# A change to a kernel

A Trainium2 kernel in Tile for eight cores. Each change is traced through the code before it is run; then its result is given, and at the end why.

## The inputs

From the reference program:

~~~python
kernel_name = 'mk_hybrid_d1_jaxref_r8_71bbf6'
~~~

The reference program's inputs, by name, type and shape, before any split over the cores:

~~~text
L0_attn_a_in_features: bfloat16 [8, 512, 128]
L0_attn_a_w_q: bfloat16 [1024, 128]
L0_attn_a_w_k: bfloat16 [1024, 128]
L0_attn_a_w_v: bfloat16 [1024, 128]
L0_attn_a_w_o: bfloat16 [128, 1024]
L0_attn_b_Wq: bfloat16 [16, 128, 64]
L0_attn_b_Wk: bfloat16 [16, 128, 64]
L0_attn_b_Wv: bfloat16 [16, 128, 64]
L0_attn_b_Wo: bfloat16 [1024, 128]
L0_attn_b_gamma: bfloat16 [128]
L0_attn_b_beta: bfloat16 [128]
L0_ffn_Win: bfloat16 [128, 64]
L0_ffn_bin_: bfloat16 [64]
L0_ffn_W1: bfloat16 [64, 16]
L0_ffn_b1: bfloat16 [64, 16]
L0_ffn_W2: bfloat16 [64, 16]
L0_ffn_b2: bfloat16 [64]
L0_ffn_Wout: bfloat16 [64, 128]
L0_ffn_bout: bfloat16 [128]
~~~

## The kernel

This version passes the check below.

~~~python
import heapq
from concourse import bass, mybir
F32 = mybir.dt.float32
BF16 = mybir.dt.bfloat16
ACT = mybir.ActivationFunctionType
ALU = mybir.AluOpType
ENG = mybir.EngineType
AX = mybir.AxisListType.X
def input_shard_spec():
    cores = ("core_a", "core_b", "hbm")
    return {
        "L0_attn_a_in_features": (cores, None, None),
        "L0_attn_b_Wq": (cores, None, None),
        "L0_attn_b_Wk": (cores, None, None),
    }
PE_COL = 0.55
LAT = {"PE": 190, "DVE": 130, "ACT": 150, "POOL": 170, "DMA": 0}
def c_pe(cols, n=1):
    return {"PE": max(cols * PE_COL, 27.0 * n)}
def dve_ps(n):
    return 66 + n / 0.96
def act_ps(n):
    return 51 + 0.833 * n
class Op:
    __slots__ = ("cost", "fn", "reads", "writes", "take", "give", "bias", "deps", "succ", "prio", "eng", "end", "idx", "start", "after", "name", "ready0")
    def __init__(self, name, cost, fn, reads, writes, take, give, bias, ready0):
        self.name, self.cost, self.fn, self.reads, self.writes = name, cost, fn, reads, writes
        self.take, self.give, self.bias, self.ready0 = take, give, bias, ready0
        self.deps, self.succ, self.after = set(), [], set()
class Plan:
    def __init__(self):
        self.ops = []
    def op(self, name, cost, fn, r=(), w=(), take=None, give=None, bias=0.0, ready=0.0):
        o = Op(name, cost, fn, tuple(r), tuple(w), take, give, bias, ready)
        self.ops.append(o)
        return o
    def schedule(self, slots, caps):
        last_w, readers = {}, {}
        for i, o in enumerate(self.ops):
            o.idx = i
            for k in o.reads:
                if k in last_w:
                    o.deps.add(last_w[k])
                readers.setdefault(k, []).append(o)
            for k in o.writes:
                if k in last_w:
                    o.deps.add(last_w[k])
                for q in readers.pop(k, ()):
                    if q is not o:
                        o.deps.add(q)
                last_w[k] = o
            o.deps.discard(o)
            for d in o.deps:
                d.succ.append(o)
        for o in reversed(self.ops):
            c = min(o.cost.values())
            o.prio = c + max([s.prio + 160 for s in o.succ], default=0.0)
        free = {kind: [(0.0, s) for s in ids] for kind, ids in slots.items()}
        last_give = {}
        held, place = {}, {}
        count = {}
        tfree = {"PE": 0.0, "DVE": 0.0, "ACT": 0.0, "POOL": 0.0, "DMA": 0.0}
        pend = {o.idx: len(o.deps) for o in self.ops}
        avail = [o for o in self.ops if not o.deps]
        order = []
        left = len(self.ops)
        while left:
            best = None
            for o in avail:
                base = o.ready0
                slot = None
                if o.take:
                    tag, kind = o.take
                    cap = caps.get(tag.split(".")[0])
                    if not free[kind] or (cap and count.get(tag.split(".")[0], 0) >= cap):
                        continue
                    slot = min(free[kind])
                    base = max(base, slot[0])
                for e, c in o.cost.items():
                    t = base
                    for d in o.deps:
                        lat = 0 if (d.eng == e and e in ("PE", "POOL")) else LAT[d.eng]
                        if d.end + lat > t:
                            t = d.end + lat
                    t = max(t, tfree[e])
                    key = (t, -(o.prio - o.bias), t + c)
                    if best is None or key < best[0]:
                        best = (key, o, e, c, slot, t)
            assert best is not None, ("stuck", [o.name for o in avail][:20], held)
            _, o, e, c, slot, t = best
            o.start, o.end, o.eng = t, t + c, e
            tfree[e] = t + c
            if o.take:
                tag, kind = o.take
                free[kind].remove(slot)
                held[tag] = (kind, slot[1])
                place[tag] = slot[1]
                if slot[1] in last_give:
                    o.after.add(last_give[slot[1]])
                g = tag.split(".")[0]
                count[g] = count.get(g, 0) + 1
            if o.give:
                kind, s = held.pop(o.give)
                free[kind].append((o.end + 60, s))
                last_give[s] = o
                count[o.give.split(".")[0]] -= 1
            order.append((t, o, e))
            avail.remove(o)
            left -= 1
            for s in o.succ:
                pend[s.idx] -= 1
                if not pend[s.idx]:
                    avail.append(s)
        return order, place, max(o.end for o in self.ops)
    def emission(self, order):
        queues = {e: [] for e in ("DMA", "ACT", "DVE", "POOL", "PE")}
        n = 0
        for _, o, e in order:
            queues[e].append(o)
            n += 1
        done, pos, out = set(), {e: 0 for e in queues}, []
        while len(out) < n:
            for e, q in queues.items():
                if pos[e] < len(q) and all(d.idx in done for d in q[pos[e]].deps | q[pos[e]].after):
                    o = q[pos[e]]
                    pos[e] += 1
                    done.add(o.idx)
                    out.append(o)
                    break
            else:
                raise AssertionError("no order")
        return out
class Slots:
    def __init__(self):
        self.tiles, self.place = {}, {}
    def __call__(self, tag):
        return self.tiles[self.place[tag]]
def kernel(tc, ins, outs):
    nc = tc.nc
    x_in = ins["L0_attn_a_in_features"]
    out = outs[0]
    plan, ps = Plan(), Slots()
    op = plan.op
    V, A, G, T = nc.vector, nc.scalar, nc.gpsimd, nc.tensor
    with (
        tc.sbuf_pool(name="const", bufs=1) as cp,
        tc.psum_pool(name="ps", bufs=1) as pp,
    ):
        def sb(name, shape, dt=BF16):
            return cp.tile(shape, dt, name=name)
        for i in range(2):
            ps.tiles["S%d" % i] = pp.tile([128, 1024], F32, name="psS%d" % i)
        for i in range(4):
            ps.tiles["M%d" % i] = pp.tile([128, 512], F32, name="psM%d" % i)
        ff = lambda n: ins["L0_ffn_" + n]
        x0 = sb("x0", [128, 4, 128])
        wqa, wka, wva = (sb(n, [128, 8, 128]) for n in ("wqa", "wka", "wva"))
        woa = sb("woa", [128, 1024])
        wqb, wkb = sb("wqb", [128, 2, 64]), sb("wkb", [128, 2, 64])
        win1, w1bc = sb("win1", [128, 64]), sb("w1bc", [128, 1024])
        wout = sb("wout", [128, 128])
        w2, b1row, win0 = sb("w2", [128, 8]), sb("b1row", [1, 1024]), sb("win0", [128, 64])
        binrow, b2, bout = sb("binrow", [1, 64]), sb("b2", [128, 1]), sb("bout", [1, 128])
        wvb, wob = sb("wvb", [128, 16, 64]), sb("wob", [128, 8, 128])
        gam, bet = sb("gam", [128, 128]), sb("bet", [128, 128])
        sy, sc = nc.sync.dma_start, nc.scalar.dma_start
        sy(out=x0[:], in_=x_in[0].rearrange("(t p) d -> p t d", p=128))
        sc(out=wqa[:], in_=ins["L0_attn_a_w_q"][:, :].rearrange("(p c) i -> p c i", p=128))
        sy(out=wka[:], in_=ins["L0_attn_a_w_k"][:, :].rearrange("(p c) i -> p c i", p=128))
        sc(out=woa[:], in_=ins["L0_attn_a_w_o"][:, :])
        sy(out=wva[:], in_=ins["L0_attn_a_w_v"][:, :].rearrange("(p c) i -> p c i", p=128))
        sy(out=wqb[:], in_=ins["L0_attn_b_Wq"][:, :, :].rearrange("h d e -> d h e"))
        sy(out=wkb[:], in_=ins["L0_attn_b_Wk"][:, :, :].rearrange("h d e -> d h e"))
        sy(out=w1bc[:], in_=ff("W1")[:, :].rearrange("m h -> (m h)").partition_broadcast(128))
        sy(out=win1[:], in_=ff("Win")[:, :])
        sy(out=win0[:], in_=ff("Win")[0, :].partition_broadcast(128))
        sy(out=binrow[:], in_=ff("bin_")[:].unsqueeze(0))
        sy(out=b1row[:], in_=ff("b1")[:, :].rearrange("m h -> (m h)").unsqueeze(0))
        sy(out=w2[:], in_=ff("W2")[:, :].rearrange("m (k c) -> (m k) c", k=2))
        for k in range(2):
            sy(out=wout[k::2, :], in_=ff("Wout")[:, :])
        for k in range(2):
            sy(out=b2[k::2, :], in_=ff("b2")[:].unsqueeze(1))
        sy(out=bout[:], in_=ff("bout")[:].unsqueeze(0))
        sy(out=wvb[:], in_=ins["L0_attn_b_Wv"][:, :, :].rearrange("h d e -> d h e"))
        sy(out=wob[:], in_=ins["L0_attn_b_Wo"][:, :].rearrange("(c p) d -> p c d", p=128))
        sy(out=bet[:], in_=ins["L0_attn_b_beta"][:].partition_broadcast(128))
        sy(out=gam[:], in_=ins["L0_attn_b_gamma"][:].partition_broadcast(128))
        nc.scalar.preload_act_table_set("natural_log_exp_and_others")
        ident = sb("ident", [128, 128])
        dummy = sb("dummy", [128, 512])
        epst = sb("epst", [128, 2], F32)
        vb = sb("vb", [128, 4, 132])
        va = sb("va", [128, 4, 16, 65])
        one1 = sb("one1", [1, 128])
        V.memset(dummy[:], 0.0)
        V.memset(ident[:], 1.0)
        G.affine_select(ident[:], ident[:], pattern=[[1, 128]], compare_op=ALU.is_equal, fill=0.0, base=0, channel_multiplier=-1)
        V.memset(epst[:, 0:1], 1e-5)
        V.memset(epst[:, 1:2], 1e-3)
        V.memset(vb[:, :, 128:129], 1.0)
        V.memset(va[:, :, :, 64:65], 1.0)
        V.memset(one1[:], 1.0)
        xnT1, tq = sb("xnT1", [128, 512]), sb("tq", [128, 512])
        x1, x2, x3 = (sb(n, [128, 4, 128], F32) for n in ("x1", "x2", "x3"))
        x4 = sb("x4", [128, 4, 128])
        lsum = sb("lsum", [128, 68], F32)
        xn3 = sb("xn3", [128, 4, 128])
        xnT2, xnT3, xnT4 = (sb(n, [128, 512]) for n in ("xnT2", "xnT3", "xnT4"))
        x2b = sb("x2b", [128, 4, 128], F32)
        ah = sb("ah", [128, 16, 128])
        amat, bmat = sb("amat", [128, 128]), sb("bmat", [128, 128])
        woT = sb("woT", [128, 8, 128])
        w2o, winc = sb("w2o", [128, 8, 128]), sb("winc", [128, 8, 64, 2])
        cb = sb("cb", [128, 128], F32)
        wind = sb("wind", [128, 64])
        w2s, g0 = sb("w2s", [128, 8], F32), sb("g0", [128, 128])
        def cols(t):
            return slice(t * 128, t * 128 + 128)
        def bf(tag, n):
            return ps(tag)[:, 0 : (n + 1) // 2].bitcast(BF16)
        def evac(name, tag, dst, src, n, r, w, bias=0.0, give=True, eng=("DVE", "ACT"), half=False):
            cost = {}
            if "DVE" in eng:
                cost["DVE"] = dve_ps(n / 2 if half else n)
            if "ACT" in eng:
                cost["ACT"] = act_ps(n)
            op(name, cost, lambda e: (V.tensor_copy if e == "DVE" else A.copy)(dst(), src()), r, w, give=tag if give else None, bias=bias)
        def ln(name, x, xk, ts, which=0, bias=0.0, bf_src=False, xn=None, xnT=None, one=False):
            n = len(ts)
            st, mv = sb("st_" + name, [128, n, 6], F32), sb("mv_" + name, [128, n, 2], F32)
            lg, rs = sb("lg_" + name, [128, n], F32), sb("rs_" + name, [128, n], F32)
            k = lambda s: s + "_" + name
            for j, t in enumerate(ts):
                op(k("stats"), {"DVE": 202}, lambda e, j=j, t=t: V.bn_stats(st[:, j, :], x[:, t, :]), [xk(t)], [k("st%d" % j)], bias=bias, ready=2450 if bf_src else 0)
                op(k("aggr"), {"DVE": 75}, lambda e, j=j: V.bn_aggr(mv[:, j, :], st[:, j, :]), [k("st%d" % j)], [k("mv%d" % j)], bias=bias)
            op(k("ln"), {"ACT": 188}, lambda e: A.activation(lg[:], mv[:, :, 1], ACT.Ln, bias=epst[:, which : which + 1]), [k("mv%d" % j) for j in range(n)], [k("lg")], bias=bias)
            op(k("rs"), {"ACT": 95}, lambda e: A.activation(rs[:], lg[:], ACT.Exp, scale=-0.5), [k("lg")], [k("rs")], bias=bias)
            if xnT is None:
                return mv, rs
            if xn is None:
                xn = sb("xn_" + name, [128, 4, 128])
            f0 = 0
            if one:
                f0 = 1
                for t in ts:
                    G.memset(xn[:, t, 0:1], 1.0)
            tag = "mm." + k("pt")
            for j, t in enumerate(ts):
                op(k("xn"), {"DVE": 225 if bf_src else 257}, lambda e, j=j, t=t: V.tensor_scalar(xn[:, t, f0:], x[:, t, f0:], mv[:, j, 0:1], rs[:, j : j + 1], ALU.subtract, ALU.mult),
                   [xk(t), k("mv%d" % j), k("rs")], [k("xn%d" % t)], bias=bias)
            for j, t in enumerate(ts):
                op(k("tr"), c_pe(128), lambda e, j=j, t=t: T.transpose(bf(tag, n * 128)[:, cols(j)], xn[:, t, :], ident[:]), [k("xn%d" % t)] + [k("pt0")] * (j > 0), [k("pt%d" % j)], take=(tag, "M") if j == 0 else None, bias=bias)
            evac(k("xnT"), tag, lambda: xnT[:, ts[0] * 128 : (ts[-1] + 1) * 128], lambda: bf(tag, n * 128), n * 128, [k("pt%d" % j) for j in range(n)], [k("xnT%d" % t) for t in ts], bias=bias, half=True)
        def fold_a():
            def f(e):
                for c in range(8):
                    T.matmul(ps("mm.pa")[:, :128], lhsT=wqa[:, c, :], rhs=wka[:, c, :], start=c == 0, stop=c == 7)
            op("pa", c_pe(1024), f, [], ["pa"], take=("mm.pa", "M"), ready=4300)
            evac("amat", "mm.pa", lambda: amat[:], lambda: ps("mm.pa")[:, :128], 128, ["pa"], ["amat"])
        def fold_v():
            wov = woa[:].rearrange("o (p c) -> o p c", c=8)
            def f(e):
                for c in range(8):
                    T.transpose(bf("mm.pw", 1024)[:, cols(c)], wov[:, :, c], ident[:])
            op("pw", c_pe(1024), f, [], ["pw"], take=("mm.pw", "M"), ready=5200)
            evac("woT", "mm.pw", lambda: woT[:].rearrange("p c j -> p (c j)"), lambda: bf("mm.pw", 1024), 1024, ["pw"], ["woT"], half=True)
            def f2(e):
                for c in range(8):
                    T.matmul(ps("mm.pb")[:, :128], lhsT=wva[:, c, :], rhs=woT[:, c, :], start=c == 0, stop=c == 7)
            op("pb", c_pe(1024), f2, ["woT"], ["pb"], take=("mm.pb", "M"), ready=6000)
            evac("bmat", "mm.pb", lambda: bmat[:], lambda: ps("mm.pb")[:, :128], 128, ["pb"], ["bmat"])
        def fold_b(bias):
            ahm = sb("ahm", [128, 2, 128])
            for src, nme in ((wqb, "wqT"), (wkb, "wkT")):
                dst = sb(nme, [128, 128])
                tag = "mm." + nme
                op("tr_" + nme, c_pe(128), lambda e, tag=tag, src=src: T.transpose(bf(tag, 128), src[:].rearrange("p h e -> p (h e)"), ident[:]), [], ["p" + nme], take=(tag, "M"), bias=bias, ready=7600)
                evac(nme, tag, lambda dst=dst: dst[:], lambda tag=tag: bf(tag, 128), 128, ["p" + nme], [nme], bias=bias, half=True)
                if nme == "wqT":
                    wqT = dst
                else:
                    wkT = dst
            for h in range(2):
                r = slice(64 * h, 64 * h + 64)
                tag = "mm.pah%d" % h
                op("pah", c_pe(128), lambda e, r=r, tag=tag: T.matmul(ps(tag)[:, :128], lhsT=wqT[r, :], rhs=wkT[r, :], start=True, stop=True), ["wqT", "wkT"], ["pah%d" % h], take=(tag, "M"), bias=bias)
                evac("ahm", tag, lambda h=h: ahm[:, h, :], lambda tag=tag: ps(tag)[:, :128], 128, ["pah%d" % h], ["ahm%d" % h], bias=bias)
            def f(e):
                with tc.collective(replica_groups=[list(range(8))], shared_outs=[ah[:]], sems=1) as cc:
                    (recv,) = cc.sems
                    cc.remote_dma_broadcast_einops(ah[:].rearrange("p (r h) j -> p r (h j)", r=8), ahm[:].rearrange("p h j -> p (h j)"), remote_sem=recv, repeat="R p f -> S p R f")
                    cc.wait_inc(recv, 16, acquire=[ah[:]])
            op("send_ah", {"POOL": 500}, f, ["ahm0", "ahm1"], ["ahs"], bias=bias)
            op("recv_ah", {"DMA": 2300}, lambda e: None, ["ahs"], ["ah"], bias=bias)
        def ffn_weights(bias):
            rd = 9000
            op("wind", {"DVE": 100}, lambda e: V.tensor_tensor(wind[:], win1[:], win0[:], ALU.subtract), [], ["wind"], bias=bias, ready=rd)
            op("wind0", {"DVE": 80}, lambda e: V.tensor_copy(wind[0:1, :], binrow[:]), ["wind"], ["wind"], bias=bias, ready=rd + 500)
            op("winc", {"POOL": 2330}, lambda e: G.tensor_tensor(winc[:], wind[:].unsqueeze(1).unsqueeze(3).to_broadcast([128, 8, 64, 2]), w1bc[:].rearrange("p (m k c) -> p c m k", k=2, c=8), ALU.mult), ["wind"], ["winc"], bias=bias)
            op("winc0", {"DVE": 1140}, lambda e: V.tensor_tensor(winc[0:1], winc[0:1], b1row[:].rearrange("p (m k c) -> p c m k", k=2, c=8), ALU.add), ["winc"], ["winc"], bias=bias)
            op("w2s", {"DVE": 70}, lambda e: V.tensor_copy(w2s[:], w2[:]), [], ["w2s"], bias=bias, ready=rd + 1500)
            op("w2o", {"POOL": 1850}, lambda e: G.tensor_tensor(w2o[:], wout[:].unsqueeze(1).to_broadcast([128, 8, 128]), w2s[:].unsqueeze(2).to_broadcast([128, 8, 128]), ALU.mult), ["w2s"], ["w2o"], bias=bias, ready=rd + 2500)
            op("g0", {"DVE": 135}, lambda e: V.tensor_scalar(g0[:], b2[:].to_broadcast([128, 128]), 0.5, None, ALU.mult), [], ["g0"], bias=bias, ready=rd + 5000)
            def f(e):
                T.matmul(ps("mm.pcb")[:, :128], lhsT=g0[:], rhs=wout[:], start=True, stop=False)
                T.matmul(ps("mm.pcb")[:, :128], lhsT=one1[:], rhs=bout[:], start=False, stop=True)
            op("pcb", c_pe(256), f, ["g0"], ["pcb"], take=("mm.pcb", "M"), bias=bias)
            evac("cb", "mm.pcb", lambda: cb[:], lambda: ps("mm.pcb")[:, :128], 128, ["pcb"], ["cb"], bias=bias)
        def ffn(name, x, xk, xnT, xnk, t, dst, dk, bias=0.0):
            k = lambda s: s + "_" + name
            xc, h = sb("xc_" + name, [128, 128], F32), sb("h_" + name, [128, 8, 128])
            op(k("xc"), {"POOL": 409}, lambda e: G.tensor_tensor(xc[:], x[:, t, :], cb[:], ALU.add), [xk, "cb"], [k("xc")], bias=bias + 600)
            tu = "S." + k("u")
            u = lambda: ps(tu)[:].rearrange("p (c q) -> p c q", q=128)
            def fu(e, cs):
                for c in cs:
                    T.matmul(u()[:, c, :], lhsT=winc[:, c].rearrange("p m k -> p (m k)"), rhs=xnT[:, cols(t)], start=True, stop=True)
            def f2(e):
                for c in range(8):
                    T.matmul(ps("mm." + k("pf"))[:, :128], lhsT=h[:, c, :], rhs=w2o[:, c, :], start=c == 0, stop=c == 7)
            hv = lambda c0, c1: h[:, c0:c1, :].rearrange("p c q -> p (c q)")
            op(k("u0"), c_pe(512), lambda e: fu(e, range(4)), [xnk, "winc"], [k("u0")], take=(tu, "S"), bias=bias)
            op(k("u1"), c_pe(512), lambda e: fu(e, range(4, 8)), [xnk, "winc", k("u0")], [k("u1")], bias=bias)
            op(k("h0"), {"DVE": 602}, lambda e: V.tensor_scalar(hv(0, 4), ps(tu)[:, 0:512], 0.0, None, ALU.max), [k("u0")], [k("h0")], bias=bias)
            op(k("h1"), {"ACT": 478}, lambda e: A.activation(hv(4, 8), ps(tu)[:, 512:1024], ACT.Relu), [k("u1"), k("h0")], [k("h1")], give=tu, bias=bias)
            op(k("pf"), c_pe(1024), f2, [k("h0"), k("h1"), "w2o"], [k("pf")], take=("mm." + k("pf"), "M"), bias=bias)
            op(k("dst"), {"DVE": 200}, lambda e: V.tensor_tensor(dst[:, t, :], ps("mm." + k("pf"))[:, :128], xc[:], ALU.add), [k("pf"), k("xc")], [dk], give="mm." + k("pf"), bias=bias)
        def proj_a(ts):
            n = len(ts)
            cs = slice(ts[0] * 128, (ts[-1] + 1) * 128)
            xk = ["xnT%d_l1_%d" % (t, ts[0]) for t in ts]
            q, v = "mm.ptq%d" % ts[0], "mm.pvb%d" % ts[0]
            op("ptq", c_pe(n * 128), lambda e: T.matmul(ps(q)[:, : n * 128], lhsT=amat[:], rhs=xnT1[:, cs], start=True, stop=True), xk + ["amat"], [q], take=(q, "M"))
            evac("tq", q, lambda: tq[:, cs], lambda: ps(q)[:, : n * 128], n * 128, [q], ["tq%d" % t for t in ts])
            def f(e):
                for j, t in enumerate(ts):
                    T.matmul(ps(v)[:, cols(j)], lhsT=xnT1[:, cols(t)], rhs=bmat[:], start=True, stop=True)
            op("pvb", c_pe(n * 128), f, xk + ["bmat"], [v], take=(v, "M"))
            evac("vb", v, lambda: vb[:, ts[0] : ts[0] + n, 0:128], lambda: ps(v)[:, : n * 128].rearrange("p (t j) -> p t j", j=128), n * 128, [v], ["vb%d" % t for t in ts])
        def attn_a(t, bias):
            w = (t + 1) * 128
            ts_, tp = "S.a%d" % t, "pv.a%d" % t
            pe = sb("pea_%d" % t, [128, 4, 128])
            l1 = ["xnT%d_l1_%d" % (kt, 2 * (kt // 2)) for kt in range(t + 1)]
            def f(e):
                for kt in range(t + 1):
                    T.matmul(ps(ts_)[:, cols(kt)], lhsT=xnT1[:, cols(kt)], rhs=tq[:, cols(t)], start=True, stop=True)
            def f2(e):
                for kt in range(t + 1):
                    T.matmul(ps(tp)[:, 0:129], lhsT=pe[:, kt, :], rhs=vb[:, kt, 0:129], start=kt == 0, stop=kt == t)
            k = lambda s: "%sa%d" % (s, t)
            op(k("s"), c_pe(w), f, l1 + ["tq%d" % t], [k("s")], take=(ts_, "S"), bias=bias)
            op(k("exp"), {"ACT": act_ps(w)}, lambda e: A.activation(pe[:, 0 : t + 1, :].rearrange("p a q -> p (a q)"), ps(ts_)[:, :w], ACT.Exp, scale=1.0 / 32.0), [k("s")], [k("pe")], give=ts_, bias=bias)
            op(k("mask"), {"POOL": 238}, lambda e: G.affine_select(pe[:, t, :], pe[:, t, :], pattern=[[1, 128]], compare_op=ALU.is_ge, fill=0.0, base=0, channel_multiplier=-1), [k("pe")], [k("pe")], bias=bias)
            op(k("pv"), c_pe((t + 1) * 129), f2, [k("pe")] + ["vb%d" % kt for kt in range(t + 1)], [k("pv")], take=(tp, "M"), bias=bias)
            op(k("rcp"), {"DVE": 71}, lambda e: V.reciprocal(lsum[:, 64 + t : 65 + t], ps(tp)[:, 128:129]), [k("pv")], [k("rcp")], bias=bias)
            op(k("x1"), {"DVE": 263}, lambda e: V.scalar_tensor_tensor(x1[:, t, :], ps(tp)[:, 0:128], lsum[:, 64 + t : 65 + t], x0[:, t, :], ALU.mult, ALU.add), [k("rcp")], ["x1_%d" % t], give=tp, bias=bias)
        thb = [sb("th%d" % t, [128, 16, 128]) for t in range(4)]
        def proj_b(t, bias):
            xk = "xnT%d_l3_%d" % (t, t)
            op("x2b%d" % t, {"POOL": 381}, lambda e: G.tensor_tensor(x2b[:, t, :], x2[:, t, :], bet[:], ALU.add), ["x2_%d" % t], ["x2b%d" % t], bias=bias + 6000)
            th = thb[t]
            for q4 in range(4):
                tag = "mm.th%d_%d" % (t, q4)
                def f(e, q4=q4, tag=tag):
                    for c in range(4):
                        T.matmul(ps(tag)[:, cols(c)], lhsT=ah[:, q4 * 4 + c, :], rhs=xnT3[:, cols(t)], start=True, stop=True)
                op("pth", c_pe(512), f, [xk, "ah"], [tag], take=(tag, "M"), bias=bias)
                evac("th", tag, lambda q4=q4: th[:, q4 * 4 : q4 * 4 + 4, :].rearrange("p h q -> p (h q)"), lambda tag=tag: ps(tag)[:], 512, [tag], ["th%d_%d" % (t, q4)], bias=bias)
            for hf in range(2):
                tag = "mm.va%d_%d" % (t, hf)
                op("pva", c_pe(512), lambda e, hf=hf, tag=tag: T.matmul(ps(tag)[:], lhsT=xnT3[:, cols(t)], rhs=wvb[:, hf * 8 : hf * 8 + 8, :].rearrange("p h e -> p (h e)"), start=True, stop=True), [xk], [tag], take=(tag, "M"), bias=bias)
                evac("va", tag, lambda hf=hf: va[:, t, hf * 8 : hf * 8 + 8, 0:64], lambda tag=tag: ps(tag)[:].rearrange("p (h e) -> p h e", e=64), 512, [tag], ["va%d_%d" % (t, hf)], bias=bias)
        PVG = [(0, 6), (6, 12), (12, 16)]
        def attn_b(t, bias):
            th = thb[t]
            blocks = [(q4, kt) for q4 in range(4) for kt in range(t, -1, -1)]
            pexp = sb("pexp%d" % t, [128, 4 * (t + 1), 512])
            loc = {}
            for b0 in range(0, len(blocks), 2):
                tag = "S.b%d_%d" % (t, b0)
                def f(e, b0=b0, tag=tag):
                    for u in range(2):
                        q4, kt = blocks[b0 + u]
                        T.matmul(ps(tag)[:, u * 512 : u * 512 + 512], lhsT=xnT3[:, cols(kt)], rhs=th[:, q4 * 4 : q4 * 4 + 4, :].rearrange("p h q -> p (h q)"), start=True, stop=True)
                bl = blocks[b0 : b0 + 2]
                op("s" + tag, c_pe(1024), f, ["th%d_%d" % (t, q4) for q4, _ in bl] + ["xnT%d_l3_%d" % (kt, kt) for _, kt in bl], [tag], take=(tag, "S"), bias=bias)
                op("e" + tag, {"ACT": 904}, lambda e, b0=b0, tag=tag: A.activation(pexp[:, b0 : b0 + 2, :].rearrange("p a q -> p (a q)"), ps(tag)[:], ACT.Exp, scale=0.125), [tag], ["p%d_%d_%d" % (t, q4, kt) for q4, kt in bl], give=tag, bias=bias)
                for u in range(2):
                    q4, kt = blocks[b0 + u]
                    loc[(q4, kt)] = b0 + u
                    if kt == t:
                        pk = "p%d_%d_%d" % (t, q4, kt)
                        def m(e, i=b0 + u):
                            dg = pexp[:, i, :].rearrange("p (h q) -> p h q", q=128)
                            G.affine_select(dg, dg, pattern=[[0, 4], [1, 128]], compare_op=ALU.is_ge, fill=0.0, base=0, channel_multiplier=-1)
                        op("m" + tag, {"POOL": 579}, m, [pk], [pk], bias=bias)
            ctx, ctxT = sb("ctx%d" % t, [128, 16, 64]), sb("ctxT%d" % t, [128, 8, 128])
            tpy = "py.%d" % t
            k = lambda s, i="": "%s%d_b%s" % (s, t, i)
            for gi, (h0, h1) in enumerate(PVG):
                n = h1 - h0
                tag = "pv.b%d_%d" % (t, gi)
                def f(e, h0=h0, h1=h1, tag=tag):
                    for h in range(h0, h1):
                        for kt in range(t + 1):
                            T.matmul(ps(tag)[:, (h - h0) * 65 : (h - h0) * 65 + 65], lhsT=pexp[:, loc[(h // 4, kt)], (h % 4) * 128 : (h % 4) * 128 + 128], rhs=va[:, kt, h, :], start=kt == 0, stop=kt == t)
                q4s = sorted({h // 4 for h in range(h0, h1)})
                hfs = sorted({h // 8 for h in range(h0, h1)})
                op("pv" + tag, c_pe(n * (t + 1) * 65, n * (t + 1)), f, ["p%d_%d_%d" % (t, q4, kt) for q4 in q4s for kt in range(t + 1)] + ["va%d_%d" % (kt, hf) for hf in hfs for kt in range(t + 1)], [k("pv", gi)], take=(tag, "M"), bias=bias)
                pv3 = lambda n=n, tag=tag: ps(tag)[:, 0 : n * 65].rearrange("p (h e) -> p h e", e=65)
                rl = lsum[:, t * 16 + h0 : t * 16 + h1]
                op("rc" + tag, {"DVE": 96}, lambda e, rl=rl, pv3=pv3: V.reciprocal(rl, pv3()[:, :, 64]), [k("pv", gi)], [k("rl", gi)], bias=bias)
                op("cx" + tag, {"DVE": dve_ps(n * 64)}, lambda e, rl=rl, pv3=pv3, h0=h0, h1=h1, n=n: V.tensor_tensor(ctx[:, h0:h1, :], pv3()[:, :, 0:64], rl.unsqueeze(2).to_broadcast([128, n, 64]), ALU.mult), [k("rl", gi)], [k("cx", gi)], give=tag, bias=bias)
                c0, c1 = h0 // 2, h1 // 2
                tt = "mm.ct%d_%d" % (t, gi)
                def f3(e, c0=c0, c1=c1, tt=tt):
                    for c in range(c0, c1):
                        T.transpose(bf(tt, 512)[:, cols(c - c0)], ctx[:, 2 * c : 2 * c + 2, :].rearrange("p h e -> p (h e)"), ident[:])
                op("tr" + tt, c_pe((c1 - c0) * 128), f3, [k("cx", gi)], [tt], take=(tt, "M"), bias=bias)
                evac("ctxT", tt, lambda c0=c0, c1=c1: ctxT[:, c0:c1, :].rearrange("p c q -> p (c q)"), lambda c0=c0, c1=c1, tt=tt: bf(tt, 512)[:, : (c1 - c0) * 128], (c1 - c0) * 128, [tt], [k("ctxT", gi)], bias=bias, half=True)
            def f4(e):
                for c in range(8):
                    T.matmul(ps("mm." + tpy)[:, :128], lhsT=ctxT[:, c, :], rhs=wob[:, c, :], start=c == 0, stop=c == 7)
            op("py%d" % t, c_pe(1024), f4, [k("ctxT", i) for i in range(3)], [tpy], take=("mm." + tpy, "M"), bias=bias)
            y = sb("y%d" % t, [128, 1, 128], F32)
            op("y%d" % t, {"DVE": 202}, lambda e: V.tensor_tensor(y[:, 0, :], ps("mm." + tpy)[:, :128], xn3[:, t, :], ALU.add), [tpy, "xn%d_l3_%d" % (t, t)], [k("y")], give="mm." + tpy, bias=bias)
            nm = "y%d" % t
            mv, rs = ln(nm, y, lambda _: k("y"), [0], which=1, bias=bias)
            yg = sb("yg%d" % t, [128, 128], F32)
            op("yg%d" % t, {"DVE": 263}, lambda e: V.scalar_tensor_tensor(yg[:], y[:, 0, :], mv[:, 0, 0:1], gam[:], ALU.subtract, ALU.mult), [k("y"), "mv0_" + nm], [k("yg")], bias=bias)
            op("x3%d" % t, {"DVE": 263}, lambda e: V.scalar_tensor_tensor(x3[:, t, :], yg[:], rs[:, 0:1], x2b[:, t, :], ALU.mult, ALU.add), [k("yg"), "rs_" + nm, "x2b%d" % t], ["x3_%d" % t], bias=bias)
        def gather(t0, n, bias=0.0):
            every = sb("every%d" % t0, [128, 8, n * 128])
            def f(e):
                mine = x4[:, t0 : t0 + n, :].rearrange("p t f -> p (t f)")
                with tc.collective(replica_groups=[list(range(8))], shared_outs=[every[:]], sems=1) as cc:
                    (recv,) = cc.sems
                    cc.remote_dma_broadcast_einops(every[:], mine, remote_sem=recv, repeat="R p f -> S p R f")
                    cc.wait_inc(recv, 16, acquire=[every[:]])
                for j in range(n):
                    t = t0 + j
                    sy(out=out[:, t * 128 : t * 128 + 128, :].rearrange("b p d -> p b d"), in_=every[:, :, cols(j)])
            op("gather%d" % t0, {"POOL": 500}, f, ["x4_%d" % t for t in range(t0, t0 + n)], ["every%d" % t0], bias=bias)
        TB = 3000.0
        ln("l1_0", x0, lambda t: "x0", [0, 1], bf_src=True, xnT=xnT1)
        ln("l1_2", x0, lambda t: "x0", [2, 3], bf_src=True, xnT=xnT1, bias=500)
        fold_a()
        fold_v()
        proj_a([0, 1])
        proj_a([2, 3])
        ffn_weights(0.0)
        fold_b(0.0)
        for t in range(4):
            bz = t * TB
            attn_a(t, bz)
            ln("l2_%d" % t, x1, lambda t: "x1_%d" % t, [t], bias=bz, xnT=xnT2, one=True)
            ffn("f1_%d" % t, x1, "x1_%d" % t, xnT2, "xnT%d_l2_%d" % (t, t), t, x2, "x2_%d" % t, bias=bz)
            ln("l3_%d" % t, x2, lambda t: "x2_%d" % t, [t], bias=bz, xn=xn3, xnT=xnT3)
            proj_b(t, bz)
            attn_b(t, bz)
            ln("l4_%d" % t, x3, lambda t: "x3_%d" % t, [t], bias=bz, xnT=xnT4, one=True)
            ffn("f2_%d" % t, x3, "x3_%d" % t, xnT4, "xnT%d_l4_%d" % (t, t), t, x4, "x4_%d" % t, bias=bz)
        gather(0, 2)
        gather(2, 1)
        gather(3, 1)
        order, place, span = plan.schedule({"S": ["S0", "S1"], "M": ["M0", "M1", "M2", "M3"]}, {"pv": 2})
        ps.place = place
        with tc.manual_schedule(engines={ENG.PE, ENG.DVE, ENG.Activation, ENG.Pool}):
            for o in plan.emission(order):
                o.fn(o.eng)
~~~

## The check

Each version is built for the chip and then run in the instruction-level simulator with its race detector on. The run must end, and the outputs must be finite and agree with the reference within bounds. A version can fail by a data race, a semaphore race, a deadlock, NaN or inf, wrong values, a read of memory that it has not written, or a refusal by the build. The simulator fills memory that was never written with NaN and refuses most reads of bytes that still belong to an earlier tile. Tile gives a tile its slot at its first write; tiles of one tag take their slots in the order in which the code first writes them, while other ready work may be reordered; a deadlock over slots is found when the kernel is built.

## Change 1, to the kernel above

~~~diff
--- before.py
+++ after.py
@@ -148,9 +148,7 @@
     ):
         def sb(name, shape, dt=BF16):
             return cp.tile(shape, dt, name=name)
-        for i in range(2):
-            ps.tiles["S%d" % i] = pp.tile([128, 1024], F32, name="psS%d" % i)
-        for i in range(4):
+        for i in range(8):
             ps.tiles["M%d" % i] = pp.tile([128, 512], F32, name="psM%d" % i)
         ff = lambda n: ins["L0_ffn_" + n]
         x0 = sb("x0", [128, 4, 128])
@@ -158,44 +156,46 @@
         woa = sb("woa", [128, 1024])
         wqb, wkb = sb("wqb", [128, 2, 64]), sb("wkb", [128, 2, 64])
         win1, w1bc = sb("win1", [128, 64]), sb("w1bc", [128, 1024])
-        wout = sb("wout", [128, 128])
+        wout, wout2 = sb("wout", [64, 128]), sb("wout2", [128, 128])
         w2, b1row, win0 = sb("w2", [128, 8]), sb("b1row", [1, 1024]), sb("win0", [128, 64])
-        binrow, b2, bout = sb("binrow", [1, 64]), sb("b2", [128, 1]), sb("bout", [1, 128])
+        binrow, b2, bout = sb("binrow", [1, 64]), sb("b2", [64, 1]), sb("bout", [1, 128])
         wvb, wob = sb("wvb", [128, 16, 64]), sb("wob", [128, 8, 128])
         gam, bet = sb("gam", [128, 128]), sb("bet", [128, 128])
         sy, sc = nc.sync.dma_start, nc.scalar.dma_start
+        wv3 = lambda n: ins["L0_attn_a_w_" + n][:, :].rearrange("(p c) i -> p c i", p=128)
+        hde = lambda n: ins["L0_attn_b_W" + n][:, :, :].rearrange("h d e -> d h e")
         sy(out=x0[:], in_=x_in[0].rearrange("(t p) d -> p t d", p=128))
-        sc(out=wqa[:], in_=ins["L0_attn_a_w_q"][:, :].rearrange("(p c) i -> p c i", p=128))
-        sy(out=wka[:], in_=ins["L0_attn_a_w_k"][:, :].rearrange("(p c) i -> p c i", p=128))
+        sc(out=wqb[:], in_=hde("q"))
+        sy(out=wkb[:], in_=hde("k"))
+        sc(out=wqa[:], in_=wv3("q"))
+        sy(out=wka[:], in_=wv3("k"))
+        nc.scalar.preload_act_table_set("natural_log_exp_and_others")
         sc(out=woa[:], in_=ins["L0_attn_a_w_o"][:, :])
-        sy(out=wva[:], in_=ins["L0_attn_a_w_v"][:, :].rearrange("(p c) i -> p c i", p=128))
-        sy(out=wqb[:], in_=ins["L0_attn_b_Wq"][:, :, :].rearrange("h d e -> d h e"))
-        sy(out=wkb[:], in_=ins["L0_attn_b_Wk"][:, :, :].rearrange("h d e -> d h e"))
-        sy(out=w1bc[:], in_=ff("W1")[:, :].rearrange("m h -> (m h)").partition_broadcast(128))
+        sy(out=wva[:], in_=wv3("v"))
+        sc(out=w1bc[:], in_=ff("W1")[:, :].rearrange("m h -> (m h)").partition_broadcast(128))
         sy(out=win1[:], in_=ff("Win")[:, :])
         sy(out=win0[:], in_=ff("Win")[0, :].partition_broadcast(128))
         sy(out=binrow[:], in_=ff("bin_")[:].unsqueeze(0))
         sy(out=b1row[:], in_=ff("b1")[:, :].rearrange("m h -> (m h)").unsqueeze(0))
+        sy(out=wout[:], in_=ff("Wout")[:, :])
         sy(out=w2[:], in_=ff("W2")[:, :].rearrange("m (k c) -> (m k) c", k=2))
-        for k in range(2):
-            sy(out=wout[k::2, :], in_=ff("Wout")[:, :])
-        for k in range(2):
-            sy(out=b2[k::2, :], in_=ff("b2")[:].unsqueeze(1))
+        sy(out=b2[:], in_=ff("b2")[:].unsqueeze(1))
         sy(out=bout[:], in_=ff("bout")[:].unsqueeze(0))
-        sy(out=wvb[:], in_=ins["L0_attn_b_Wv"][:, :, :].rearrange("h d e -> d h e"))
+        sy(out=wvb[:], in_=hde("v"))
+        sy(out=bet[:], in_=ins["L0_attn_b_beta"][:].partition_broadcast(128))
         sy(out=wob[:], in_=ins["L0_attn_b_Wo"][:, :].rearrange("(c p) d -> p c d", p=128))
-        sy(out=bet[:], in_=ins["L0_attn_b_beta"][:].partition_broadcast(128))
         sy(out=gam[:], in_=ins["L0_attn_b_gamma"][:].partition_broadcast(128))
-        nc.scalar.preload_act_table_set("natural_log_exp_and_others")
         ident = sb("ident", [128, 128])
         dummy = sb("dummy", [128, 512])
         epst = sb("epst", [128, 2], F32)
         vb = sb("vb", [128, 4, 132])
         va = sb("va", [128, 4, 16, 65])
         one1 = sb("one1", [1, 128])
+        V.memset(ident[:], 1.0)
         V.memset(dummy[:], 0.0)
-        V.memset(ident[:], 1.0)
         G.affine_select(ident[:], ident[:], pattern=[[1, 128]], compare_op=ALU.is_equal, fill=0.0, base=0, channel_multiplier=-1)
+        dup = sb("dup", [64, 64, 2])
+        V.tensor_copy(dup[:], ident[0:64, 0:64].unsqueeze(2).to_broadcast([64, 64, 2]))
         V.memset(epst[:, 0:1], 1e-5)
         V.memset(epst[:, 1:2], 1e-3)
         V.memset(vb[:, :, 128:129], 1.0)
@@ -214,7 +214,7 @@
         w2o, winc = sb("w2o", [128, 8, 128]), sb("winc", [128, 8, 64, 2])
         cb = sb("cb", [128, 128], F32)
         wind = sb("wind", [128, 64])
-        w2s, g0 = sb("w2s", [128, 8], F32), sb("g0", [128, 128])
+        w2s, g0 = sb("w2s", [128, 8], F32), sb("g0", [64, 128])
         def cols(t):
             return slice(t * 128, t * 128 + 128)
         def bf(tag, n):
@@ -247,7 +247,7 @@
                     G.memset(xn[:, t, 0:1], 1.0)
             tag = "mm." + k("pt")
             for j, t in enumerate(ts):
-                op(k("xn"), {"DVE": 225 if bf_src else 257}, lambda e, j=j, t=t: V.tensor_scalar(xn[:, t, f0:], x[:, t, f0:], mv[:, j, 0:1], rs[:, j : j + 1], ALU.subtract, ALU.mult),
+                op(k("xn"), {"DVE": 225} if bf_src else {"DVE": 257, "POOL": 590}, lambda e, j=j, t=t: (G if e == "POOL" else V).tensor_scalar(xn[:, t, f0:], x[:, t, f0:], mv[:, j, 0:1], rs[:, j : j + 1], ALU.subtract, ALU.mult),
                    [xk(t), k("mv%d" % j), k("rs")], [k("xn%d" % t)], bias=bias)
             for j, t in enumerate(ts):
                 op(k("tr"), c_pe(128), lambda e, j=j, t=t: T.transpose(bf(tag, n * 128)[:, cols(j)], xn[:, t, :], ident[:]), [k("xn%d" % t)] + [k("pt0")] * (j > 0), [k("pt%d" % j)], take=(tag, "M") if j == 0 else None, bias=bias)
@@ -300,8 +300,10 @@
             op("winc", {"POOL": 2330}, lambda e: G.tensor_tensor(winc[:], wind[:].unsqueeze(1).unsqueeze(3).to_broadcast([128, 8, 64, 2]), w1bc[:].rearrange("p (m k c) -> p c m k", k=2, c=8), ALU.mult), ["wind"], ["winc"], bias=bias)
             op("winc0", {"DVE": 1140}, lambda e: V.tensor_tensor(winc[0:1], winc[0:1], b1row[:].rearrange("p (m k c) -> p c m k", k=2, c=8), ALU.add), ["winc"], ["winc"], bias=bias)
             op("w2s", {"DVE": 70}, lambda e: V.tensor_copy(w2s[:], w2[:]), [], ["w2s"], bias=bias, ready=rd + 1500)
-            op("w2o", {"POOL": 1850}, lambda e: G.tensor_tensor(w2o[:], wout[:].unsqueeze(1).to_broadcast([128, 8, 128]), w2s[:].unsqueeze(2).to_broadcast([128, 8, 128]), ALU.mult), ["w2s"], ["w2o"], bias=bias, ready=rd + 2500)
-            op("g0", {"DVE": 135}, lambda e: V.tensor_scalar(g0[:], b2[:].to_broadcast([128, 128]), 0.5, None, ALU.mult), [], ["g0"], bias=bias, ready=rd + 5000)
+            op("pwo", c_pe(128), lambda e: T.matmul(ps("mm.pwo")[:, :128], lhsT=dup[:].rearrange("p m k -> p (m k)"), rhs=wout[:], start=True, stop=True), [], ["pwo"], take=("mm.pwo", "M"), bias=bias, ready=rd + 1200)
+            evac("wout2", "mm.pwo", lambda: wout2[:], lambda: ps("mm.pwo")[:, :128], 128, ["pwo"], ["wout2"], bias=bias)
+            op("w2o", {"POOL": 1850}, lambda e: G.tensor_tensor(w2o[:], wout2[:].unsqueeze(1).to_broadcast([128, 8, 128]), w2s[:].unsqueeze(2).to_broadcast([128, 8, 128]), ALU.mult), ["w2s", "wout2"], ["w2o"], bias=bias)
+            op("g0", {"DVE": 135}, lambda e: V.tensor_scalar(g0[:], b2[:].to_broadcast([64, 128]), 1.0, None, ALU.mult), [], ["g0"], bias=bias, ready=rd + 5000)
             def f(e):
                 T.matmul(ps("mm.pcb")[:, :128], lhsT=g0[:], rhs=wout[:], start=True, stop=False)
                 T.matmul(ps("mm.pcb")[:, :128], lhsT=one1[:], rhs=bout[:], start=False, stop=True)
@@ -311,19 +313,25 @@
             k = lambda s: s + "_" + name
             xc, h = sb("xc_" + name, [128, 128], F32), sb("h_" + name, [128, 8, 128])
             op(k("xc"), {"POOL": 409}, lambda e: G.tensor_tensor(xc[:], x[:, t, :], cb[:], ALU.add), [xk, "cb"], [k("xc")], bias=bias + 600)
-            tu = "S." + k("u")
-            u = lambda: ps(tu)[:].rearrange("p (c q) -> p c q", q=128)
-            def fu(e, cs):
-                for c in cs:
-                    T.matmul(u()[:, c, :], lhsT=winc[:, c].rearrange("p m k -> p (m k)"), rhs=xnT[:, cols(t)], start=True, stop=True)
+            tu = ["mm." + k("u%d" % i) for i in range(2)]
+            def fu(e, i):
+                for c in range(4 * i, 4 * i + 4):
+                    T.matmul(ps(tu[i])[:, cols(c - 4 * i)], lhsT=winc[:, c].rearrange("p m k -> p (m k)"), rhs=xnT[:, cols(t)], start=True, stop=True)
             def f2(e):
                 for c in range(8):
                     T.matmul(ps("mm." + k("pf"))[:, :128], lhsT=h[:, c, :], rhs=w2o[:, c, :], start=c == 0, stop=c == 7)
             hv = lambda c0, c1: h[:, c0:c1, :].rearrange("p c q -> p (c q)")
-            op(k("u0"), c_pe(512), lambda e: fu(e, range(4)), [xnk, "winc"], [k("u0")], take=(tu, "S"), bias=bias)
-            op(k("u1"), c_pe(512), lambda e: fu(e, range(4, 8)), [xnk, "winc", k("u0")], [k("u1")], bias=bias)
-            op(k("h0"), {"DVE": 602}, lambda e: V.tensor_scalar(hv(0, 4), ps(tu)[:, 0:512], 0.0, None, ALU.max), [k("u0")], [k("h0")], bias=bias)
-            op(k("h1"), {"ACT": 478}, lambda e: A.activation(hv(4, 8), ps(tu)[:, 512:1024], ACT.Relu), [k("u1"), k("h0")], [k("h1")], give=tu, bias=bias)
+            op(k("u0"), c_pe(512), lambda e: fu(e, 0), [xnk, "winc"], [k("u0")], take=(tu[0], "M"), bias=bias)
+            op(k("u1"), c_pe(512), lambda e: fu(e, 1), [xnk, "winc"], [k("u1")], take=(tu[1], "M"), bias=bias)
+            def relu(i):
+                def f(e):
+                    if e == "DVE":
+                        V.tensor_scalar(hv(4 * i, 4 * i + 4), ps(tu[i])[:], 0.0, None, ALU.max)
+                    else:
+                        A.activation(hv(4 * i, 4 * i + 4), ps(tu[i])[:], ACT.Relu)
+                op(k("h%d" % i), {"DVE": 598, "ACT": 478}, f, [k("u%d" % i)], [k("h%d" % i)], give=tu[i], bias=bias)
+            relu(0)
+            relu(1)
             op(k("pf"), c_pe(1024), f2, [k("h0"), k("h1"), "w2o"], [k("pf")], take=("mm." + k("pf"), "M"), bias=bias)
             op(k("dst"), {"DVE": 200}, lambda e: V.tensor_tensor(dst[:, t, :], ps("mm." + k("pf"))[:, :128], xc[:], ALU.add), [k("pf"), k("xc")], [dk], give="mm." + k("pf"), bias=bias)
         def proj_a(ts):
@@ -350,7 +358,7 @@
                 for kt in range(t + 1):
                     T.matmul(ps(tp)[:, 0:129], lhsT=pe[:, kt, :], rhs=vb[:, kt, 0:129], start=kt == 0, stop=kt == t)
             k = lambda s: "%sa%d" % (s, t)
-            op(k("s"), c_pe(w), f, l1 + ["tq%d" % t], [k("s")], take=(ts_, "S"), bias=bias)
+            op(k("s"), c_pe(w), f, l1 + ["tq%d" % t], [k("s")], take=(ts_, "M"), bias=bias)
             op(k("exp"), {"ACT": act_ps(w)}, lambda e: A.activation(pe[:, 0 : t + 1, :].rearrange("p a q -> p (a q)"), ps(ts_)[:, :w], ACT.Exp, scale=1.0 / 32.0), [k("s")], [k("pe")], give=ts_, bias=bias)
             op(k("mask"), {"POOL": 238}, lambda e: G.affine_select(pe[:, t, :], pe[:, t, :], pattern=[[1, 128]], compare_op=ALU.is_ge, fill=0.0, base=0, channel_multiplier=-1), [k("pe")], [k("pe")], bias=bias)
             op(k("pv"), c_pe((t + 1) * 129), f2, [k("pe")] + ["vb%d" % kt for kt in range(t + 1)], [k("pv")], take=(tp, "M"), bias=bias)
@@ -378,24 +386,17 @@
             blocks = [(q4, kt) for q4 in range(4) for kt in range(t, -1, -1)]
             pexp = sb("pexp%d" % t, [128, 4 * (t + 1), 512])
             loc = {}
-            for b0 in range(0, len(blocks), 2):
-                tag = "S.b%d_%d" % (t, b0)
-                def f(e, b0=b0, tag=tag):
-                    for u in range(2):
-                        q4, kt = blocks[b0 + u]
-                        T.matmul(ps(tag)[:, u * 512 : u * 512 + 512], lhsT=xnT3[:, cols(kt)], rhs=th[:, q4 * 4 : q4 * 4 + 4, :].rearrange("p h q -> p (h q)"), start=True, stop=True)
-                bl = blocks[b0 : b0 + 2]
-                op("s" + tag, c_pe(1024), f, ["th%d_%d" % (t, q4) for q4, _ in bl] + ["xnT%d_l3_%d" % (kt, kt) for _, kt in bl], [tag], take=(tag, "S"), bias=bias)
-                op("e" + tag, {"ACT": 904}, lambda e, b0=b0, tag=tag: A.activation(pexp[:, b0 : b0 + 2, :].rearrange("p a q -> p (a q)"), ps(tag)[:], ACT.Exp, scale=0.125), [tag], ["p%d_%d_%d" % (t, q4, kt) for q4, kt in bl], give=tag, bias=bias)
-                for u in range(2):
-                    q4, kt = blocks[b0 + u]
-                    loc[(q4, kt)] = b0 + u
-                    if kt == t:
-                        pk = "p%d_%d_%d" % (t, q4, kt)
-                        def m(e, i=b0 + u):
-                            dg = pexp[:, i, :].rearrange("p (h q) -> p h q", q=128)
-                            G.affine_select(dg, dg, pattern=[[0, 4], [1, 128]], compare_op=ALU.is_ge, fill=0.0, base=0, channel_multiplier=-1)
-                        op("m" + tag, {"POOL": 579}, m, [pk], [pk], bias=bias)
+            for i, (q4, kt) in enumerate(blocks):
+                tag, pk = "S.b%d_%d" % (t, i), "p%d_%d_%d" % (t, q4, kt)
+                loc[(q4, kt)] = i
+                op("s" + tag, c_pe(512), lambda e, q4=q4, kt=kt, tag=tag: T.matmul(ps(tag)[:], lhsT=xnT3[:, cols(kt)], rhs=th[:, q4 * 4 : q4 * 4 + 4, :].rearrange("p h q -> p (h q)"), start=True, stop=True),
+                   ["th%d_%d" % (t, q4), "xnT%d_l3_%d" % (kt, kt)], [tag], take=(tag, "M"), bias=bias)
+                op("e" + tag, {"ACT": 478}, lambda e, i=i, tag=tag: A.activation(pexp[:, i, :], ps(tag)[:], ACT.Exp, scale=0.125), [tag], [pk], give=tag, bias=bias)
+                if kt == t:
+                    def m(e, i=i):
+                        dg = pexp[:, i, :].rearrange("p (h q) -> p h q", q=128)
+                        G.affine_select(dg, dg, pattern=[[0, 4], [1, 128]], compare_op=ALU.is_ge, fill=0.0, base=0, channel_multiplier=-1)
+                    op("m" + tag, {"POOL": 579}, m, [pk], [pk], bias=bias)
             ctx, ctxT = sb("ctx%d" % t, [128, 16, 64]), sb("ctxT%d" % t, [128, 8, 128])
             tpy = "py.%d" % t
             k = lambda s, i="": "%s%d_b%s" % (s, t, i)
@@ -443,6 +444,11 @@
                     t = t0 + j
                     sy(out=out[:, t * 128 : t * 128 + 128, :].rearrange("b p d -> p b d"), in_=every[:, :, cols(j)])
             op("gather%d" % t0, {"POOL": 500}, f, ["x4_%d" % t for t in range(t0, t0 + n)], ["every%d" % t0], bias=bias)
+        def warm(n, ready, w=512):
+            for i in range(n):
+                tag = "warm.%d_%d" % (ready, i)
+                op("warm", {"PE": w / 1.2 if ready < 4000 else w / 1.95}, lambda e, tag=tag: T.matmul(ps(tag)[:, :w], lhsT=dummy[:, :128], rhs=dummy[:, :w], start=True, stop=True), [], [tag], take=(tag, "M"), give=tag, bias=1e9, ready=ready)
+        warm(8, 500)
         TB = 3000.0
         ln("l1_0", x0, lambda t: "x0", [0, 1], bf_src=True, xnT=xnT1)
         ln("l1_2", x0, lambda t: "x0", [2, 3], bf_src=True, xnT=xnT1, bias=500)
@@ -465,7 +471,7 @@
         gather(0, 2)
         gather(2, 1)
         gather(3, 1)
-        order, place, span = plan.schedule({"S": ["S0", "S1"], "M": ["M0", "M1", "M2", "M3"]}, {"pv": 2})
+        order, place, span = plan.schedule({"M": ["M%d" % i for i in range(8)]}, {"S": 4, "pv": 2, "warm": 1})
         ps.place = place
         with tc.manual_schedule(engines={ENG.PE, ENG.DVE, ENG.Activation, ENG.Pool}):
             for o in plan.emission(order):
~~~

### Trace

1. The hunks, in order.
 - PSUM: two `[128, 1024]` tiles and four `[128, 512]` tiles become eight `[128, 512]` F32 tiles, M0 to M7.
 - Loads: `wout` becomes `[64, 128]`, `b2` `[64, 1]`, and `wout2` is new. Load order and queues change, and the table preload moves earlier.
 - Setup: the memsets of `ident` and `dummy` swap, and `dup` `[64, 64, 2]` is new.
 - `g0` becomes `[64, 128]`.
 - `ln`: the `xn` op may run on POOL.
 - `ffn_weights`: `pwo` and its evacuation are new; `w2o` reads `wout2`; `g0` scales by 1.0.
 - `ffn`: one two-bank tile becomes two tags `mm.u0_*` and `mm.u1_*`, with relu on either engine.
 - `attn_a` and `attn_b`: score tiles come from kind M, one bank per block.
 - `warm`: eight dummy matmuls. `schedule`: one kind, caps S 4, pv 2, warm 1.

2. PSUM space. One tile is 512 × 4 = 2048 bytes, one bank. Eight make 16384 bytes per partition, which the Trainium skill's PSUM page gives as the whole memory. Before, 2 × 4096 + 4 × 2048 gave the same figure. It fits exactly.

3. Does any tile overrun its bank? `attn_a` writes `ps(ts_)[:, cols(kt)]` for kt up to 3, so columns to 512. `fu` with i=1 runs c=4..7 and writes `cols(c - 4 * i)`, columns 0 to 511. `attn_b` writes `ps(tag)[:]`, 512 columns. `pv` writes 6 × 65 = 390. The bf16 views reach 1024 elements in 2048 bytes for `mm.pw`. No remaining code uses the old columns 512:1024.

4. Does any tag still ask for kind "S"? `slots` now holds only "M", so `free["S"]` would be a KeyError. The takes of `attn_a`, `attn_b`, `u0` and `u1` all read `"M"`, and every other take already did. The name prefix "S" remains only for the cap, read by `caps.get(tag.split(".")[0])`.

5. Take and give in one op: `warm` has `take=(tag, "M"), give=tag`. The selected op runs the take block first: remove the slot, set `held[tag]`, add `last_give` to `after`, count becomes 1. Then the give block pops `held[tag]`, appends `(o.end + 60, s)`, sets `last_give[s] = o`, and count returns to 0. `after` is filled before `last_give` becomes the op itself, so it never waits on itself. The cap of 1 therefore never blocks a later warm op. All eight close this way.

6. Who writes what `warm` reads? `V.memset(dummy[:], 0.0)` stands before the scheduled region and covers all 512 columns. The output is never read. The next taker of that bank is on PE, or comes later in emission, and its `start=True` replaces the contents. A transpose overwrites as well. A zero matmul leaves no residue that any reader sees.

7. Can the greedy scheduler stick on slots? A tile is released by its evacuation, by `exp`, by `cx`, by `x1` or by relu, none of which needs another slot. The exception is `pf`: its `dst` needs `xc`, which needs `cb`, which needs `mm.pcb`. At most four f1 tiles can wait on that, since f2 needs x3, downstream of f1's dst. Four slots remain, and their S, pv and mm holders release themselves, so `pcb` gets one. A multi-transpose `mm.pt` tile waits only for `xn`, which takes no slot. `w2o` now needs `pwo`, whose evacuation frees it without anything else.

8. Can emission cycle? Selection picks an op only after its deps were picked, and a slot enters `free` only after its giver was picked. So selection order satisfies `deps | after` and each engine queue at once. The loop in `emission` always finds a head. Each function is called in that order, so a taker's first write follows the giver's read in program order, and Tile orders the tile's accesses. A bank reused across engines is covered by that.

9. The two relu halves. Before, `h1` listed `h0`, because both read one tile and gave it once. Now `relu(0)` reads `u0` and gives `tu[0]`; `relu(1)` reads `u1` and gives `tu[1]`. They may run on DVE and ACT at the same time, but in different banks and in disjoint columns of `h`. The Trainium skill's PSUM page puts the collision at one bank and quadrant, so separate banks are clean. `i` is bound as the argument of `relu`, so no late binding occurs. `pf` reads both keys.

10. Loop variables in `attn_b`. The score lambda binds `q4`, `kt` and `tag`; the exp lambda binds `i` and `tag`; `m` binds `i`. For t=0 there are four blocks, i=0..3, all kt=0; for t=3 sixteen, and i=0 is (0,3) with the mask, i=3 is (0,0) without, i=15 is (3,0). `loc[(q4, kt)] = i` matches the `pexp` index. The mask op reads and writes `pk`, so `pv`, declared later, depends on the mask rather than on the raw exp.

11. Legality of `xn` on POOL. Its operands are `xn`, `x`, `mv` and `rs`, all SBUF from `sb`; the engine's ban on PSUM is not met. Both pointer scalars are F32. The memset of column 0 is also on G, and `f0 = 1` leaves it disjoint. Could stale reads across POOL cores matter? The producers of what the op reads, `x`, `mv` and `rs`, are on DVE or ACT, which Tile orders. The op's engine string arrives as `e`, as `(G if e == "POOL" else V)` needs.

12. Could POOL work placed behind a collective block it? `send_ah` carries `cc.wait_inc(recv, 16, ...)`. Its send depends on `ahm`, computed earlier in emission, and every core runs one program. At worst a later `xn` is delayed. No `xn` queued after it is needed by any core's send of that same collective.

13. The folded weights. `dup[m, m', k]` is 1 where m = m', read from `ident` after G's `affine_select`; the copy stands after it in program order. `pwo` contracts 64 rows: out[2m+k, d] = Wout[m, d], identical to the old `wout[k::2, :]` loads. One product of 1 per output is exact, and the bf16 cast restores the input. `w2o` lists `wout2` as a read, so it follows the evacuation.

14. `g0`. Before: 128 rows, each m twice at 0.5. Now 64 rows at 1.0: the same sum. `lhsT=g0` and `rhs=wout` both have 64 partitions. The second matmul with `one1` has K=1, also starting at partition 0, `start=False`, on the columns just written, so it adds. Are those different row tiles of one bank? Both start at row 0 and so share rows. `pah` for h=1 starts at row 64, but its bank passes on only after an evacuation.

15. Loads. `wv3` and `hde` build the same names and rearrangements as the removed lines. Moving `w1bc`, `wqb` to the ACT queue keeps hardware generation, without casts or transposes. `w2`, `bet`, `wob` are still loaded once. No old reader of `wout` or `b2` at 128 partitions remains: only `pwo`, `pcb` and `g0`. SBUF growth is about 512 bytes a partition.

16. Weighing. No step found a fault. The riskiest new access is the immediate reuse of a bank after a warm matmul, or by the split relu tiles; `o.after.add(last_give[slot[1]])` together with emission order closes it. A residual risk is the builder's treatment of `tensor_scalar` on POOL. The forecast is that the version passes.

Verdict before the run: it passes the check (chance of passing: 89 in 100).

### Result

The version passed the check.

## Why change 1 passed

A near version read memory that it had not written, or went out of bounds:

~~~text
concourse.bass_interp.WorkerFailure: Worker process crashed during simulation: 1 (exit code 1), 2 (exit code 1), 4 (exit code 1), 5 (exit code 1), 6 (exit code 1), 7 (exit code 1)
Worker 1 raised RuntimeError: Attempt to read data for sbuf tensor wout2_118 (id: 16) accessed memory that's uninitialized
(The other workers' errors are in this exception's `raised`, and on stderr.)
~~~

From that version to this one:

~~~diff
--- before.py
+++ after.py
@@ -301,7 +301,7 @@
             op("winc0", {"DVE": 1140}, lambda e: V.tensor_tensor(winc[0:1], winc[0:1], b1row[:].rearrange("p (m k c) -> p c m k", k=2, c=8), ALU.add), ["winc"], ["winc"], bias=bias)
             op("w2s", {"DVE": 70}, lambda e: V.tensor_copy(w2s[:], w2[:]), [], ["w2s"], bias=bias, ready=rd + 1500)
-            op("w2o", {"POOL": 1850}, lambda e: G.tensor_tensor(w2o[:], wout2[:].unsqueeze(1).to_broadcast([128, 8, 128]), w2s[:].unsqueeze(2).to_broadcast([128, 8, 128]), ALU.mult), ["w2s", "wout2"], ["w2o"], bias=bias)
             op("pwo", c_pe(128), lambda e: T.matmul(ps("mm.pwo")[:, :128], lhsT=dup[:].rearrange("p m k -> p (m k)"), rhs=wout[:], start=True, stop=True), [], ["pwo"], take=("mm.pwo", "M"), bias=bias, ready=rd + 1200)
             evac("wout2", "mm.pwo", lambda: wout2[:], lambda: ps("mm.pwo")[:, :128], 128, ["pwo"], ["wout2"], bias=bias)
+            op("w2o", {"POOL": 1850}, lambda e: G.tensor_tensor(w2o[:], wout2[:].unsqueeze(1).to_broadcast([128, 8, 128]), w2s[:].unsqueeze(2).to_broadcast([128, 8, 128]), ALU.mult), ["w2s", "wout2"], ["w2o"], bias=bias)
             op("g0", {"DVE": 135}, lambda e: V.tensor_scalar(g0[:], b2[:].to_broadcast([64, 128]), 1.0, None, ALU.mult), [], ["g0"], bias=bias, ready=rd + 5000)
             def f(e):
~~~

The easiest break was the new producer chain for `wout2`. No DMA fills it, as two DMAs filled the old 128-row `wout`: the `pwo` matmul of `dup` and `wout` writes PSUM, `evac("wout2", ...)` copies that to SBUF, and only then may `w2o` read it.

The rule comes from the code. `Plan.schedule` walks `self.ops` in declaration order, and `if k in last_w: o.deps.add(last_w[k])` gives a read a dependency only on a writer declared earlier. Here `evac("wout2", ...)` stands above `op("w2o", ...)`, so the read key `"wout2"` resolves to the evacuation, and `emission` places `w2o` after it.

In the near version `w2o` stood above both ops, with the same read list `["w2s", "wout2"]`. Then `last_w` had no `"wout2"`. The later evacuation only gained a dependency on `w2o` as an earlier reader. `w2o` was therefore emitted first and read a tile nobody had written, which the message reports: `sbuf tensor wout2_118` "accessed memory that's uninitialized". Tile takes its dependencies from the traced order and could not repair that.

The other risk, bank reuse, is held by `o.after.add(last_give[slot[1]])`, each release coming from the tile's last reader, or for `warm`, whose tile nobody reads, from the matmul itself.

On a chip. No chip run of this version is shown, and a pass in the simulator leaves that open.

The trace in hindsight. The forecast was right, and step 13 decided it: `w2o` lists `wout2` and so follows the evacuation. It omitted the condition that makes this true, the evacuation's earlier declaration.
Step 12 is false in "At worst a later `xn` is delayed", where it means that the wait holds POOL: by default `wait_inc` executes nothing and holds no engine; this core's later reads and writes of the acquired `ah` wait.
Step 7's list of releases leaves out `y`, which frees the `py` tile and needs no slot; its conclusion that `pf` is the exception stands.
The pass settles step 16's doubt about `tensor_scalar` on POOL for the build only if the scheduler chose POOL there, which is not shown.

To carry over. When a buffer's producer moves from a load into planned ops, check that the producing op is declared before every op that lists its key, since this planner links a read only to an earlier declared writer.
